# Two slots for the raw relative-position weights between ScalarE and VectorE

A Trainium2 kernel in raw Bass, reviewed for correctness before it was run.

## The reference

~~~python
import numpy as np
import jax
import jax.numpy as jnp
def _softmax(x, axis=-1):
    return jax.nn.softmax(x, axis=axis)
def _gelu(x):
    return jax.nn.gelu(x, approximate=True)
def _silu(x):
    return jax.nn.silu(x)
def _sigmoid(x):
    return jax.nn.sigmoid(x)
def _layernorm(x, axis=-1, eps=1e-05):
    m = jnp.mean(x, axis=axis, keepdims=True)
    v = jnp.var(x, axis=axis, keepdims=True)
    return (x - m) / jnp.sqrt(v + eps)
def _scatter_add(tgt, idx, src, axis=0):
    return tgt.at[idx].add(src)
def _segment_sum(src, seg, n):
    return jax.ops.segment_sum(src, seg, n)
kernel_name = 'mk_prb_d1_jaxref_r8_ee417d'
def setup_inputs(seed: int=0):
    np.random.seed(seed)
    _w = jnp.asarray
    def _L0_attn_setup():
        import jax, jax.numpy as jnp
        import numpy as np
        import math
        B, T, E, H, DQ, NB, MAXLEN = (4, 128, 128, 16, 64, 10, 128)
        NEG = -1000000000.0
        def _attn_forward(X, Wq, bq, Wk, Wv, Wproj, bproj, Wr, br, b_nd):
            b, t, e = X.shape
            maxlen = b_nd.shape[1]
            nb = b_nd.shape[0]
            h = H
            dq = Wq.shape[1] // h
            Q = (X @ Wq + bq).reshape(b, t, h, dq).transpose(0, 2, 1, 3)
            K = (X @ Wk).reshape(b, t, h, dq).transpose(0, 2, 1, 3)
            V = (X @ Wv).reshape(b, t, h, dq).transpose(0, 2, 1, 3)
            R = (X @ Wr + br).reshape(b, t, h, nb).transpose(0, 2, 1, 3)
            d = jnp.arange(t)[:, None] - jnp.arange(t)[None, :]
            valid = (d >= 0) & (d < maxlen)
            bias = jnp.where(valid, 0.0, NEG).astype(jnp.float32)
            D_ntT = jnp.where(valid[None, :, :], b_nd[:, jnp.clip(d, 0, maxlen - 1)], 0.0)
            extra = jnp.einsum('bhtn,ntp->bhtp', R, D_ntT)
            logits = jnp.einsum('bhtd,bhpd->bhtp', Q, K) / math.sqrt(dq) + bias + extra
            W = jax.nn.softmax(logits, axis=-1)
            A = jnp.einsum('bhtp,bhpd->bhtd', W, V)
            A = A.transpose(0, 2, 1, 3).reshape(b, t, h * dq)
            return A @ Wproj + bproj
        key = jax.random.key(seed)
        k = jax.random.split(key, 10)
        X = jax.random.normal(k[0], (B, T, E), jnp.float32)
        Wq = jax.random.normal(k[1], (E, H * DQ), jnp.float32) * (0.1 / math.sqrt(E))
        bq = jnp.zeros((H * DQ,), jnp.float32)
        Wk = jax.random.normal(k[2], (E, H * DQ), jnp.float32) * (0.2 / math.sqrt(E))
        Wv = jax.random.normal(k[3], (E, H * DQ), jnp.float32) * (1.0 / math.sqrt(E))
        Wproj = jax.random.normal(k[4], (H * DQ, E), jnp.float32) * (1.0 / math.sqrt(H * DQ))
        bproj = jnp.zeros((E,), jnp.float32)
        Wr = jax.random.normal(k[5], (E, H * NB), jnp.float32) * (0.1 / math.sqrt(E))
        br = jnp.zeros((H * NB,), jnp.float32)
        b_nd = jax.random.normal(k[6], (NB, MAXLEN), jnp.float32) * 0.2
        return dict(X=X, Wq=Wq, bq=bq, Wk=Wk, Wv=Wv, Wproj=Wproj, bproj=bproj, Wr=Wr, br=br, b_nd=b_nd)
    _L0_attn_in = _L0_attn_setup()
    def _L0_ffn_setup():
        import jax, jax.numpy as jnp
        import numpy as np
        TOP_K = 2
        key = jax.random.key(seed)
        ks = jax.random.split(key, 6)
        B, T, H, E, F = (2, 256, 128, 8, 512)
        s = 0.02
        return {'hidden_states': jax.random.normal(ks[0], (B, T, H), dtype=jnp.float32), 'router_w': jax.random.normal(ks[1], (E, H), dtype=jnp.float32) * s, 'w1': jax.random.normal(ks[2], (E, F, H), dtype=jnp.float32) * s, 'b1': jax.random.normal(ks[3], (E, F), dtype=jnp.float32) * s, 'w2': jax.random.normal(ks[4], (E, H, F), dtype=jnp.float32) * s, 'b2': jax.random.normal(ks[5], (E, H), dtype=jnp.float32) * s}
    _L0_ffn_in = _L0_ffn_setup()
    _d = {'L0_attn_X': _L0_attn_in['X'], 'L0_attn_Wq': _L0_attn_in['Wq'], 'L0_attn_bq': _L0_attn_in['bq'], 'L0_attn_Wk': _L0_attn_in['Wk'], 'L0_attn_Wv': _L0_attn_in['Wv'], 'L0_attn_Wproj': _L0_attn_in['Wproj'], 'L0_attn_bproj': _L0_attn_in['bproj'], 'L0_attn_Wr': _L0_attn_in['Wr'], 'L0_attn_br': _L0_attn_in['br'], 'L0_attn_b_nd': _L0_attn_in['b_nd'], 'L0_ffn_router_w': _L0_ffn_in['router_w'], 'L0_ffn_w1': _L0_ffn_in['w1'], 'L0_ffn_b1': _L0_ffn_in['b1'], 'L0_ffn_w2': _L0_ffn_in['w2'], 'L0_ffn_b2': _L0_ffn_in['b2']}
    _x0 = _d['L0_attn_X']
    _d['L0_attn_X'] = jax.random.normal(jax.random.fold_in(jax.random.key(seed), 1), (32, 256, 128), dtype=_x0.dtype)
    del _x0
    return _d
def reference(L0_attn_X, L0_attn_Wq, L0_attn_bq, L0_attn_Wk, L0_attn_Wv, L0_attn_Wproj, L0_attn_bproj, L0_attn_Wr, L0_attn_br, L0_attn_b_nd, L0_ffn_router_w, L0_ffn_w1, L0_ffn_b1, L0_ffn_w2, L0_ffn_b2):
    def _L0_attn_ref(X, Wq, bq, Wk, Wv, Wproj, bproj, Wr, br, b_nd):
        import jax, jax.numpy as jnp
        import numpy as np
        import math
        B, T, E, H, DQ, NB, MAXLEN = (4, 128, 128, 16, 64, 10, 128)
        NEG = -1000000000.0
        def _attn_forward(X, Wq, bq, Wk, Wv, Wproj, bproj, Wr, br, b_nd):
            b, t, e = X.shape
            maxlen = b_nd.shape[1]
            nb = b_nd.shape[0]
            h = H
            dq = Wq.shape[1] // h
            Q = (X @ Wq + bq).reshape(b, t, h, dq).transpose(0, 2, 1, 3)
            K = (X @ Wk).reshape(b, t, h, dq).transpose(0, 2, 1, 3)
            V = (X @ Wv).reshape(b, t, h, dq).transpose(0, 2, 1, 3)
            R = (X @ Wr + br).reshape(b, t, h, nb).transpose(0, 2, 1, 3)
            d = jnp.arange(t)[:, None] - jnp.arange(t)[None, :]
            valid = (d >= 0) & (d < maxlen)
            bias = jnp.where(valid, 0.0, NEG).astype(jnp.float32)
            D_ntT = jnp.where(valid[None, :, :], b_nd[:, jnp.clip(d, 0, maxlen - 1)], 0.0)
            extra = jnp.einsum('bhtn,ntp->bhtp', R, D_ntT)
            logits = jnp.einsum('bhtd,bhpd->bhtp', Q, K) / math.sqrt(dq) + bias + extra
            W = jax.nn.softmax(logits, axis=-1)
            A = jnp.einsum('bhtp,bhpd->bhtd', W, V)
            A = A.transpose(0, 2, 1, 3).reshape(b, t, h * dq)
            return A @ Wproj + bproj
        return _attn_forward(X, Wq, bq, Wk, Wv, Wproj, bproj, Wr, br, b_nd)
    def _L0_ffn_ref(hidden_states, router_w, w1, b1, w2, b2):
        import jax, jax.numpy as jnp
        import numpy as np
        TOP_K = 2
        x = hidden_states
        router_logits = jnp.einsum('bth,eh->bte', x, router_w)
        topk_values, topk_indices = jax.lax.top_k(router_logits, TOP_K)
        topk_weights = jax.nn.softmax(topk_values.astype(jnp.float32), axis=-1).astype(x.dtype)
        h1 = jnp.einsum('bth,efh->btef', x, w1) + b1
        h1 = jax.nn.gelu(h1, approximate=False)
        expert_outputs = jnp.einsum('btef,ehf->bteh', h1, w2) + b2
        gather_idx = topk_indices[..., None]
        topk_expert_outputs = jnp.take_along_axis(expert_outputs, gather_idx, axis=2)
        mixed_output = jnp.sum(topk_expert_outputs * topk_weights[..., None], axis=2)
        return mixed_output
    x = L0_attn_X
    xn = _layernorm(x, axis=-1)
    x = x + _L0_attn_ref(xn, L0_attn_Wq, L0_attn_bq, L0_attn_Wk, L0_attn_Wv, L0_attn_Wproj, L0_attn_bproj, L0_attn_Wr, L0_attn_br, L0_attn_b_nd) + _L0_ffn_ref(xn, L0_ffn_router_w, L0_ffn_w1, L0_ffn_b1, L0_ffn_w2, L0_ffn_b2)
    return x
_drawn_inputs = setup_inputs
def setup_inputs(seed=0):
    import zlib
    import numpy as np
    out = dict(_drawn_inputs(seed))
    spreads = {'L0_attn_bq': (0.0, 0.8), 'L0_attn_bproj': (0.0, 0.1), 'L0_attn_br': (0.0, 0.8)}
    factors = {'L0_attn_Wq': 8.0,
     'L0_attn_Wk': 8.0,
     'L0_attn_Wr': 6.967,
     'L0_attn_b_nd': 4.653,
     'L0_ffn_b1': 8.0,
     'L0_ffn_b2': 3.954}
    for name, (base, spread) in spreads.items():
        noise = np.random.default_rng([zlib.crc32(name.encode()), seed]).standard_normal(out[name].shape)
        drawn = base * np.exp(spread * noise) if base else spread * noise
        out[name] = jnp.asarray(drawn.astype(out[name].dtype))
    for name, factor in factors.items():
        out[name] = (out[name] * factor).astype(out[name].dtype)
    return out
~~~

## The kernel before

This version passed the check below.

Parts that the change does not touch are left out, as marked.

~~~python
from contextlib import ExitStack
import concourse.bass as bass
from concourse import mybir
ALU = mybir.AluOpType
ACT = mybir.ActivationFunctionType
AX_X = mybir.AxisListType.X
F32 = mybir.dt.float32
F32R = mybir.dt.float32r
U32 = mybir.dt.uint32
I32 = mybir.dt.int32
P = 128
BANK = 512
NEG = -1.0e9
BIG = 3.0e38
EPS = 1e-5
def at(start, size):
    return slice(start, start + size) if isinstance(start, int) else bass.ds(start, size)
def here(i, h, heads, start):
    return heads if h >= 0 else not isinstance(i, int) or i > start
def wait_from(engine, semaphore, value):
    if not isinstance(value, int) or value > 0:
        engine.wait_ge(semaphore, value)
# ... lines 23 to 29 left out
def build(nc, X, Wq, bq, Wk, Wv, Wproj, bproj, Wr, br, b_nd, router_w, w1, b1, w2, b2, out):
    B, T, E = X.shape
    NB, WIN = b_nd.shape
    H = Wr.shape[1] // NB
    DQ = Wq.shape[1] // H
    NX, FF, _ = w1.shape
    TILES = B * T // P
    PAIRS = H // 2
    FC = FF // P
    BLOCKS = B * T // BANK
    PER = BANK // P
    TOP = 2
    PLACES = (TOP * B * T - NX) // BANK + NX
    HALF = B // 2
    GROUPS = H // PER
    RS = 3 * PER * NB
    SCALE = 1.0 / float(DQ) ** 0.5
    QB = 4
    assert E == P and WIN == P and T == 2 * P and 2 * DQ == P and FC == 4 and NX == 8 and H == 16
    ctx = ExitStack()
    with ctx:
# ... lines 51 to 58 left out
        def sem(name):
            return ctx.enter_context(nc.semaphore(name))
# ... lines 61 to 63 left out
        wm_lo = sb("wm_lo", [P, H, P], F32R)
        wr_hi = sb("wr_hi", [P, GROUPS * RS], F32R)
        wr_lo = sb("wr_lo", [P, GROUPS * RS], F32R)
        basis = sb("basis", [RS, BANK], F32R)
        minus_low = sb("minus_low", [P, 1])
        wv_hi = sb("wv_hi", [P, H * DQ], F32R)
# ... lines 70 to 84 left out
        lg = sb("lg", [P, TILES, NX])
        zero = sb("zero", [P, BANK])
        small_at = top[0]
        lg2 = sb("lg2", [P, TILES, NX])
# ... lines 89 to 123 left out
        stats = sb("stats", [P, TILES, 6])
        mean = sb("mean", [P, TILES])
        var = sb("var", [P, TILES])
        std = sb("std", [P, TILES])
        rstd = sb("rstd", [P, TILES])
        lgT = sb("lgT", [NX, BANK])
        rw_r = sb("rw_r", [NX, E])
        b_r = sb("b_r", [NB, WIN])
        brev_hi = sb("brev_hi", [NB, WIN], F32R)
        brev_lo = sb("brev_lo", [NB, WIN], F32R)
        bT = sb("bT", [P, NB])
        b1_r = sb("b1_r", [NX * FC, P])
        bq_r = sb("bq_r", [PAIRS, P])
        bqT = sb("bqT", [P, PAIRS])
        br_r = sb("br_r", [H, NB])
        flip = sb("flip", [P, P])
        assert top[0] <= shared + NX * ROW1 * 4, (top[0] - shared, NX * ROW1 * 4)
        top[0] = shared
        w1b = sb("w1b", [P, 2, ROW1], F32R)
        w2b = sb("w2b", [P, 2, ROW2])
        placed = sb("placed", [P, 2, PER, E])
        xb_hi = sb("xb_hi", [P, 2, BANK], F32R)
        xb_lo = sb("xb_lo", [P, 2, BANK], F32R)
        hid = sb("hid", [P, 2, FC, BANK])
        yrow = sb("yrow", [P, 2, PER, E])
        experts_end = top[0]
        top[0] = shared
        extra = sb("extra", [P, H, 3 * P])
        val = sb("val", [P, 2, H * DQ])
        br_rep = sb("br_rep", [NB, H, P])
        gst = sb("gst", [P, 2, BANK])
        xg_hi = sb("xg_hi", [P, T], F32R)
        xg_lo = sb("xg_lo", [P, T], F32R)
        xq_hi = sb("xq_hi", [P, 2 * T], F32R)
        xq_lo = sb("xq_lo", [P, 2 * T], F32R)
        r_raw = sb("r_raw", [RS, BANK])
        r_hi = sb("r_hi", [RS, BANK], F32R)
        rT = sb("rT", [RS, 2, BANK], F32R)
        qry = sb("qry", [P, QB, P])
        qry_hi = sb("qry_hi", [P, QB, P], F32R)
        qry_lo = sb("qry_lo", [P, QB, P], F32R)
        logit = sb("logit", [P, 2, 3 * P])
        low = sb("low", [P, 2, 2])
        prob = sb("prob", [P, 4, 3 * P])
        total = sb("total", [P, 4, 2])
        inv = sb("inv", [P, 4, 2])
        probT = sb("probT", [P, 4, 3 * P])
        headT = sb("headT", [P, 2, T])
        fill = sb("fill", [P, H * P])
        xrow = sb("xrow", [P, PER, E])
        yget = sb("yget", [P, PER, TOP, E])
        at_now = sb("at_now", [P, PER, TOP], U32)
        gbias = sb("gbias", [P, H * P])
        assert top[0] - H * P * 4 - PER * TOP * 4 - (TOP + 1) * PER * E * 4 >= experts_end
        assert top[0] <= nc.sbuf_usable_end, top[0]
        ps = ctx.enter_context(nc.psum_tensor("ps", [P, 8, BANK], F32))
        ROW = 2 * P
        skew = nc.dram_tensor("skew", [2 * H * P * ROW], F32)
        xn_d = nc.dram_tensor("xn_d", [B * T, E], F32)
        x_place = nc.dram_tensor("x_place", [PLACES * BANK, E], F32)
        y_place = nc.dram_tensor("y_place", [PLACES * BANK, E], F32)
        w1_d = nc.dram_tensor("w1_d", [NX, P, ROW1], F32)
        w2_d = nc.dram_tensor("w2_d", [NX, P, ROW2], F32)
        def skew_rows(tile, head, count, first, size, pitch):
            return bass.AP(skew, (tile * H + head) * P * ROW + first,
                           [[pitch, P], [P * ROW, count], [1, size]])
        x_in = [sem(f"x_in{q}") for q in range(4)]
        small_in = sem("small_in")
        w2_in = sem("w2_in")
        w1_in = sem("w1_in")
        attn_in = sem("attn_in")
# ... lines 195 to 252 left out
        g_staged = sem("g_staged")
        r_copied = sem("r_copied")
        r_high = sem("r_high")
        r_made = sem("r_made")
        skew_out = [sem(f"skew_out{n}") for n in range(2)]
        skew_in = [sem(f"skew_in{u}") for u in range(2 * GROUPS)]
# ... lines 259 to 273 left out
        PREP = [("w2", NX, False), ("small", 5, False), ("wq", 2, False), ("wk", 2, False),
                ("brev", 1, False), ("qbias", 2, False), ("wm", 4, True), ("w1", NX, True)]
        FIRST, SPLITS_BEFORE = {}, []
        n = s = 0
        for name, count, split in PREP:
            FIRST[name] = n
            for _ in range(count):
                SPLITS_BEFORE.append(s)
                s += split
            n += count
        PREP_GROUPS, PREP_SPLITS = n, s
        RING = 4
        XT_BANK, LGT_BANK, LG_BANK = (4, 5), 6, 7
        H_BANK, Y_BANK, XB_BANK = (0, 1, 2, 3), (4, 5), (6, 7)
        Q_BANK, S_BANK, PT_BANK, HEAD_BANK, MISC_BANK, OUT_BANK = (0, 1), (2, 3), 4, 5, 6, 7
        UNITS = [(0, "v", 0, 0, 0), (1, "v", 0, 1, 0), (2, "g", 2, 1, 0), (3, "g", 3, 0, 0), (4, "g", 3, 1, 0),
                 (5, "v", 1, 0, 0), (6, "v", 1, 1, 0), (9, "r", 0, 0, 1), (10, "r", 1, 0, 1), (11, "g", 0, 0, 1),
                 (12, "g", 0, 1, 1), (13, "g", 1, 0, 1), (14, "g", 1, 1, 1), (15, "g", 2, 0, 1)]
        POSITIONS_OWN = [(g, t) for _, kind, g, t, ahead in UNITS if kind == "g" and not ahead]
        POSITIONS_AHEAD = [(g, t) for _, kind, g, t, ahead in UNITS if kind == "g" and ahead]
        START = [("r", k, 0) for k in range(2)] + [("g", g, t) for g, t in POSITIONS_AHEAD]
        LAG = 7
        MOVES = (5, 6, 8, 9, 11, 12, 14, 15)
        ADDS = (2, 4)
        LAST_OWN = 7
        G_UNITS = 2 * GROUPS
# ... lines 300 to 306 left out
        def _(sp):
# ... lines 308 to 334 left out
            sp.wait_ge(zero_made, 1)
            zero_v = bass.AP(zero, 0, [[BANK, P], [1, BANK]])
            for n in range(PLACES):
                sp.dma_start(bass.AP(x_place, n * BANK * E, [[BANK, P], [1, BANK]]), zero_v).then_inc(zeroed, 16)
            xn_v = xn_d[:, :].rearrange("(u p) e -> p u e", p=P)
            def keep_rows(k, u):
# ... lines 341 to 461 left out
        def _(pool):
# ... lines 463 to 475 left out
            pool.wait_ge(attn_in, 80)
            nc.gpsimd.tensor_scalar(wv_hi[:, :], wv_r[:, :], 1.0, 1.0, ALU.mult, ALU.mult).then_inc(wv_split, 1)
            pool.wait_ge(wv_split, 1)
            nc.gpsimd.tensor_tensor(wv_lo[:, :], wv_r[:, :], wv_hi[:, :].bitcast(F32), ALU.subtract).then_inc(wv_split, 1)
            pool.wait_ge(small_in, 112)
            with pool.Fori(0, BLOCKS) as k:
                wait_apart(pool, xn_made, k + 1, const_made)
                nc.gpsimd.tensor_tensor(acc[:, at(PER * k, PER), :], acc[:, at(PER * k, PER), :],
                                        bproj_bc[:, :].unsqueeze(1).broadcast_to([P, PER, E]),
                                        ALU.add).then_inc(bproj_added, 1)
            pool.wait_ge(prep_made, FIRST["brev"])
            nc.gpsimd.memset(ones[:, :], 1.0).then_inc(scan_const, 1)
# ... lines 488 to 497 left out
            def split_q(i):
                half = at((i % 2) * T, T)
                nc.gpsimd.tensor_copy(xq_hi[:, half], xnT[:, at(i * T, T)]).then_inc(xq_made, 1)
                wait_apart(pool, xq_made, 2 * i + 1, const_made)
                nc.gpsimd.tensor_tensor(xq_lo[:, half], xnT[:, at(i * T, T)], xq_hi[:, half].bitcast(F32),
                                        ALU.subtract).then_inc(xq_made, 1)
            table_x = x_place[:, :]
# ... lines 505 to 512 left out
            def sequence(i, way, start, heads=True, more=True):
                for j in range(H if heads else LAG):
                    h = j - 2
                    if here(i, h, heads, start):
                        wait_apart(pool, inv_made, i * H + h + 1, const_made)
                        nc.gpsimd.tensor_scalar(prob[:, h % 4, 0:P], prob[:, h % 4, 0:P], inv[:, h % 4, 0:1], 1.0,
                                                ALU.mult, ALU.mult).then_inc(norm_made, 1)
                        nc.gpsimd.tensor_scalar(prob[:, h % 4, P:], prob[:, h % 4, P:], inv[:, h % 4, 1:2], 1.0,
                                                ALU.mult, ALU.mult).then_inc(norm_made, 1)
                    if j == 2 and more:
                        wait_apart(pool, s_psum, i * H, const_made)
# ... lines 524 to 538 left out
            FORTH, BACK = "forth", "back"
# ... lines 540 to 551 left out
        def _(act):
            def prep_copy(g, dst, src, scale=1.0):
                act.wait_ge(prep_made, g + 1)
                nc.scalar.activation(dst, src, ACT.Copy, scale=scale).then_inc(prep_high, 1)
            def bank(g, parts=P, cols=BANK):
                return ps[0:parts, g % RING, 0:cols]
            g = FIRST["w2"]
# ... lines 559 to 569 left out
                              bank(FIRST[w] + k))
            prep_copy(FIRST["brev"], brev[:, :], bank(FIRST["brev"], NB, WIN), -1.0)
            for k in range(2):
                prep_copy(FIRST["qbias"] + k, qbias[:, k, :], bank(FIRST["qbias"] + k, P, PAIRS), -SCALE)
            for k in range(4):
                prep_copy(FIRST["wm"] + k, wm_heads(wm_hi, k), bank4(FIRST["wm"] + k), -SCALE)
            act.wait_ge(var_ready, 1)
            nc.scalar.activation(std[:, :], var[:, :], ACT.Sqrt).then_inc(std_ready, 1)
            for k in range(2):
                act.wait_ge(xnT_psum, k + 1)
                nc.scalar.copy(xnT[:, k * BANK:(k + 1) * BANK], ps[:, XT_BANK[k % 2], :]).then_inc(xnT_made, 1)
            with act.Fori(1, BLOCKS // 2) as kk:
                for u in range(2):
                    act.wait_ge(xnT_psum, 2 * kk + (u + 1))
                    nc.scalar.copy(xnT[:, at((2 * kk + u) * BANK, BANK)],
                                   ps[:, XT_BANK[u], :]).then_inc(xnT_made, 1)
            for u in range(2):
                act.wait_ge(xn_out[u], BLOCKS // 2 * 16)
            for e in range(NX):
                prep_copy(FIRST["w1"] + e, w1s[:, e, 0:FF], bank(FIRST["w1"] + e))
            act.wait_ge(route, 1)
            nc.scalar.activation(ex[:, :], m2[:, :], ACT.Exp).then_inc(route_exp, 1)
            for k in range(GROUPS):
                act.wait_ge(gb_psum, k + 1)
                nc.scalar.copy(gbias[:, k * BANK:(k + 1) * BANK], ps[:, k % 4, :]).then_inc(gb_made, 1)
            def values(count, half, tile):
                act.wait_ge(misc_psum, count + 1)
                nc.scalar.copy(val[:, tile, half * BANK:(half + 1) * BANK], ps[:, MISC_BANK, :]).then_inc(val_made, 1)
            def queries(i, h):
                act.wait_ge(q_psum, i * H + h + 1)
                wait_from(act, s_psum, i * H + h - QB + 1)
                for a, dst in enumerate((qry, qry_hi)):
                    ins = nc.scalar.activation(dst[:, h % QB, :], ps[:, Q_BANK[h % 2], a * P:(a + 1) * P],
                                               ACT.Identity, bias=qbias[:, h % 2, h // 2:h // 2 + 1])
                ins.then_inc(q_made, 1)
            def weights(count, before):
                act.wait_ge(misc_psum, count + 1)
                wait_from(act, r_made, before)
                nc.scalar.copy(r_raw[:, :], ps[0:RS, MISC_BANK, :]).then_inc(r_copied, 1)
            def sequence(i, start, heads=True, more=True):
                for j in range(H if heads else LAG):
                    if heads and (j + 1 < H or more):
                        queries(i if j + 1 < H else i + 1, (j + 1) % H)
                    for n, (slot, kind, half, tile, ahead) in enumerate(UNITS):
                        if slot == j and kind == "v" and heads and (more or not ahead):
                            wait_from(act, head_psum, (i + ahead - 1) * PAIRS + (half + 1) * PAIRS // 2)
                            values(len(START) + i * len(UNITS) + n, half, tile)
                        if slot == j and kind == "r" and heads and more:
                            weights(len(START) + i * len(UNITS) + n, (i + 1) * 2 + half)
                    h = j - 1
                    if here(i, h, heads, start):
                        act.wait_ge(logit_made, i * H + h + 1)
                        wait_from(act, pT_psum, i * H + h - 3)
                        for t, (a, b) in enumerate(((0, P), (P, 3 * P))):
                            nc.scalar.activation(prob[:, h % 4, a:b], logit[:, h % 2, a:b], ACT.Exp, scale=-1.0,
                                                 bias=low[:, h % 2, t:t + 1],
                                                 accum_out=total[:, h % 4, t:t + 1]).then_inc(prob_made, 1)
                    h = j - 5
                    if here(i, h, heads, start) and h % 2:
                        pair = h // 2
                        act.wait_ge(head_psum, i * PAIRS + (pair + 1))
                        wait_from(act, out_psum, i * PAIRS + (pair - 1))
                        nc.scalar.copy(headT[:, pair % 2, :], ps[:, HEAD_BANK, 0:T]).then_inc(head_made, 1)
            def experts(b, u, k):
                if not isinstance(b, int) or b + 1 < PLACES:
                    high_part(b + 1, 1 - u)
                for c in range(FC):
                    if c == 0:
                        wait_from(act, y_psum, b - 1)
                        act.wait_ge(w1b_in[u], 16 * k + 16)
                    act.wait_ge(hid_psum, b * FC + c + 1)
                    nc.scalar.activation(hid[:, u, c, :], ps[:, H_BANK[c], :], ACT.Gelu,
                                         bias=w1b[:, u, 2 * FF + c:2 * FF + c + 1].bitcast(F32)).then_inc(hid_made, 1)
            def high_part(b, u):
                act.wait_ge(xb_psum, b + 1)
                wait_from(act, hid_psum, (b - 1) * FC)
                nc.scalar.copy(xb_hi[:, u, :], ps[:, XB_BANK[u], :]).then_inc(xb_high, 1)
            for s0 in (0, HALF):
                s1 = s0 + HALF
                for k in range(2):
                    weights(s0 * len(UNITS) + k, s0 * 2 + k)
                queries(s0, 0)
                sequence(s0, s0)
                with act.Fori(s0 + 1, s1 - 1) as i:
                    sequence(i, s0)
                sequence(s1 - 1, s0, more=False)
                sequence(s1, s0, heads=False, more=False)
                if s0 == 0:
                    high_part(0, 0)
                    for b in range(3):
                        experts(b, b % 2, b // 2)
                    with act.Fori(2, PLACES // 2) as m:
                        experts(2 * m - 1, 1, m - 1)
                        experts(2 * m, 0, m)
                    for b in range(PLACES - 2, PLACES):
                        experts(b, b % 2, b // 2)
        @block.vector
        def _(dve):
            chain = [0]
            def link(ins):
                chain[0] += 1
                ins.then_inc(route_chain, 1)
                dve.wait_ge(route_chain, chain[0])
            GRP = 8
            for q in range(4):
                dve.wait_ge(x_in[q], 16)
                with dve.Fori(2 * q, 2 * q + 2) as s:
                    for n in range(GRP):
                        ins = nc.vector.bn_stats(stats[:, at(GRP * s + n, 1), :].rearrange("p a b -> p (a b)"),
                                                 acc[:, at(GRP * s + n, 1), :].rearrange("p a b -> p (a b)"))
                    ins.then_inc(stats_made, 1)
            dve.wait_ge(stats_made, TILES // GRP)
            mean_e, dev_e, mean_o, dev_o = (stats[:, :, n] for n in (1, 2, 4, 5))
            link(nc.vector.tensor_tensor(mean[:, :], mean_e, mean_o, ALU.add))
            link(nc.vector.tensor_scalar(mean[:, :], mean[:, :], 0.5, None, ALU.mult))
            link(nc.vector.tensor_tensor(std[:, :], mean_e, mean_o, ALU.subtract))
            link(nc.vector.scalar_tensor_tensor(out=std[:, :], in0=std[:, :], scalar=0.25, in1=std[:, :],
                                                op0=ALU.mult, op1=ALU.mult))
            link(nc.vector.tensor_tensor(var[:, :], dev_e, dev_o, ALU.add))
            link(nc.vector.scalar_tensor_tensor(out=var[:, :], in0=var[:, :], scalar=1.0 / E, in1=std[:, :],
                                                op0=ALU.mult, op1=ALU.add))
            nc.vector.tensor_scalar(var[:, :], var[:, :], EPS, None, ALU.add).then_inc(var_ready, 1)
            def low_part(g, dst, hi, src, scale):
                dve.wait_ge(prep_high, g + 1)
                nc.vector.scalar_tensor_tensor(out=dst, in0=src, scalar=scale, in1=hi, op0=ALU.mult,
                                               op1=ALU.subtract).then_inc(prep_low, 1)
            for k in range(4):
# ... lines 697 to 712 left out
            dve.wait_ge(rstd_ready, 1)
            def norm_block(k, u, half):
                wait_from(dve, xnT_psum, k - 1)
                wait_from(dve, xn_out[u], half * 16)
                for n in range(PER):
                    ins = nc.vector.tensor_scalar(
                        xn[:, u, n, :], acc[:, at(PER * k + n, 1), :].rearrange("p a b -> p (a b)"),
                        mean[:, at(PER * k + n, 1)], rstd[:, at(PER * k + n, 1)],
                        ALU.subtract, ALU.mult)
                ins.then_inc(xn_made, 1)
            def logits_T(k):
# ... lines 724 to 756 left out
            link(nc.vector.tensor_tensor(one2[:, :, :], lg[:, :, :], over(m1), ALU.is_equal))
            link(nc.vector.tensor_tensor(one2[:, :, :], one2[:, :, :], ranks, ALU.mult))
            link(nc.vector.tensor_reduce(r1[:, :], one2[:, :, :], AX_X, ALU.max))
            link(nc.vector.tensor_tensor(one1[:, :, :], one2[:, :, :], over(r1), ALU.is_equal))
            link(nc.vector.scalar_tensor_tensor(out=lg2[:, :, :], in0=one1[:, :, :], scalar=-BIG, in1=lg[:, :, :],
                                                op0=ALU.mult, op1=ALU.add))
            link(nc.vector.tensor_reduce(m2[:, :], lg2[:, :, :], AX_X, ALU.max))
            link(nc.vector.tensor_tensor(one2[:, :, :], lg2[:, :, :], over(m2), ALU.is_equal))
            link(nc.vector.tensor_tensor(one2[:, :, :], one2[:, :, :], ranks, ALU.mult))
            link(nc.vector.tensor_reduce(r1[:, :], one2[:, :, :], AX_X, ALU.max))
            link(nc.vector.tensor_tensor(one2[:, :, :], one2[:, :, :], over(r1), ALU.is_equal))
            nc.vector.tensor_tensor(m2[:, :], m2[:, :], m1[:, :], ALU.subtract).then_inc(route, 1)
            link(nc.vector.tensor_tensor(chosen[:, :, :], one1[:, :, :], one2[:, :, :], ALU.add))
            src, d = chosen, 1
            while d < TILES:
                dst = scan[0] if src is not scan[0] else scan[1]
                nc.vector.tensor_copy(dst[:, 0:d, :], src[:, 0:d, :])
                link(nc.vector.tensor_tensor(dst[:, d:, :], src[:, d:, :], src[:, 0:TILES - d, :], ALU.add))
                src, d = dst, 2 * d
            upto = src
# ... lines 777 to 779 left out
            link(nc.vector.tensor_copy(num[:, :], numi[:, :]))
            link(nc.vector.tensor_scalar(steps[:, :], num[:, 0:BLOCKS], float(BANK), None, ALU.mult))
            per_step = [P, NX, BLOCKS]
            link(nc.vector.tensor_tensor(over_by[:, :, :], counts[:, 1, :].unsqueeze(2).broadcast_to(per_step),
                                         steps[:, :].unsqueeze(1).broadcast_to(per_step), ALU.is_gt))
            link(nc.vector.tensor_reduce(nblk[:, :], over_by[:, :, :], AX_X, ALU.add))
            src, d = nblk, 1
            while d < NX:
                dst = ends[0] if src is not ends[0] else ends[1]
                nc.vector.tensor_copy(dst[:, 0:d], src[:, 0:d])
                link(nc.vector.tensor_tensor(dst[:, d:], src[:, d:], src[:, 0:NX - d], ALU.add))
                src, d = dst, 2 * d
            end = src
            per_block = [1, PLACES, NX]
            link(nc.vector.tensor_tensor(past[:, :, :], num[0:1, :].unsqueeze(2).broadcast_to(per_block),
                                         end[0:1, :].unsqueeze(1).broadcast_to(per_block), ALU.is_ge))
            link(nc.vector.tensor_reduce(owner_f[:, :], past[:, :, :], AX_X, ALU.add))
            link(nc.vector.tensor_scalar(owner[:, 0:PLACES], owner_f[:, :], float(NX - 1), None, ALU.min))
            link(nc.vector.tensor_tensor(first[:, :], end[:, :], nblk[:, :], ALU.subtract))
            link(nc.vector.scalar_tensor_tensor(out=first[:, :], in0=first[:, :], scalar=float(BANK),
                                                in1=counts[:, 0, :], op0=ALU.mult, op1=ALU.add))
            link(nc.vector.tensor_tensor(upto[:, :, :], upto[:, :, :], chosen[:, :, :], ALU.subtract))
            link(nc.vector.tensor_tensor(upto[:, :, :], upto[:, :, :], first[:, :].unsqueeze(1).broadcast_to(wide),
                                         ALU.add))
            for k, one in enumerate((one1, one2)):
                link(nc.vector.tensor_tensor(lg2[:, :, :], one[:, :, :], upto[:, :, :], ALU.mult))
                link(nc.vector.tensor_reduce(r1[:, :], lg2[:, :, :], AX_X, ALU.add))
                link(nc.vector.tensor_copy(place[:, :, k], r1[:, :]))
            dve.wait_ge(route_exp, 1)
            link(nc.vector.tensor_scalar(den[:, :], ex[:, :], 1.0, None, ALU.add))
            link(nc.vector.reciprocal(wtop[:, :, 0], den[:, :]))
            dve.wait_ge(bproj_added, BLOCKS)
            nc.vector.tensor_tensor(wtop[:, :, 1], ex[:, :], wtop[:, :, 0], ALU.mult).then_inc(route, 1)
            dve.wait_ge(route, 2)
            dve.wait_ge(w_stored, 32)
            nc.vector.tensor_copy(br_rep[:, :, :], brT[:, :].unsqueeze(2).broadcast_to([NB, H, P])).then_inc(rep_made, 1)
            def positions(count, i, g, t):
                dve.wait_ge(misc_psum, count + 1)
                wait_from(dve, skew_out[t], (i * GROUPS + g) * 16)
                nc.vector.tensor_tensor(gst[:, t, :], ps[:, MISC_BANK, :], gbias[:, g * BANK:(g + 1) * BANK],
                                        ALU.add).then_inc(g_staged, 1)
            def queries(i, h):
                dve.wait_ge(q_made, i * H + h + 1)
                nc.vector.scalar_tensor_tensor(out=qry_lo[:, h % QB, :], in0=ps[:, Q_BANK[h % 2], P:T],
                                               scalar=qbias[:, h % 2, h // 2:h // 2 + 1],
                                               in1=qry_hi[:, h % QB, :].bitcast(F32),
                                               op0=ALU.add, op1=ALU.subtract).then_inc(q_low, 1)
            def weights(count, before, k):
                dve.wait_ge(misc_psum, count + 1)
                dve.wait_ge(r_copied, before + 1)
                nc.vector.tensor_copy(r_hi[:, :], r_raw[:, :]).then_inc(r_high, 1)
                dve.wait_ge(r_high, before + 1)
                nc.vector.scalar_tensor_tensor(out=rT[:, k, :], in0=r_hi[:, :].bitcast(F32), scalar=minus_low[0:RS, :],
                                               in1=r_raw[:, :], op0=ALU.mult, op1=ALU.add).then_inc(r_made, 1)
            dve.wait_ge(gb_made, GROUPS)
            dve.wait_ge(mask_made, 2)
            def sequence(i, start, heads=True, more=True):
                for j in range(H if heads else LAG):
                    for n, (slot, kind, g, t, ahead) in enumerate(UNITS):
                        if slot == j and kind == "g" and heads and (more or not ahead):
                            positions(len(START) + i * len(UNITS) + n, i + ahead, g, t)
                        if slot + 1 == j and kind == "r" and heads and more:
                            weights(len(START) + i * len(UNITS) + n, (i + 1) * 2 + g, g)
                    h = j - 2
                    if here(i, h, heads, start):
                        dve.wait_ge(prob_made, 2 * (i * H + h + 1))
                        wait_from(dve, norm_made, 2 * (i * H + h - 3))
                        nc.vector.reciprocal(inv[:, h % 4, :], total[:, h % 4, :]).then_inc(inv_made, 1)
                    h = j - 1
                    if here(i, h, heads, start):
                        wait_apart(dve, s_psum, i * H + h + 1, const_made)
                        wait_apart(dve, prob_made, 2 * (i * H + h - 1), const_made)
                        if h >= 0 and h % PER == 0:
                            wait_apart(dve, skew_in[2 * (h // PER)], (i + 1) * 16, const_made)
                            dve.wait_ge(skew_in[2 * (h // PER) + 1], (i + 1) * 16)
                        for t, (a, b) in enumerate(((0, P), (P, 3 * P))):
                            ins = nc.vector.tensor_tensor_reduce(
                                out=logit[:, h % 2, a:b], in0=ps[:, S_BANK[h % 2], a:b], in1=extra[:, h % H, a:b],
                                scale=1.0, scalar=BIG, op0=ALU.add, op1=ALU.min, accum_out=low[:, h % 2, t:t + 1])
                        ins.then_inc(logit_made, 1)
                    if heads and (j + 1 < H or more):
                        queries(i if j + 1 < H else i + 1, (j + 1) % H)
                    h = j - 4
                    if here(i, h, heads, start):
                        dve.wait_ge(pT_psum, i * H + h + 1)
                        wait_from(dve, head_psum, i * PAIRS + (h // 2 - 1))
                        nc.vector.tensor_copy(probT[:, h % 4, :], ps[:, PT_BANK, 0:3 * P]).then_inc(pT_made, 1)
                    if j == LAG - 1 and here(i, -1, heads, start):
                        dve.wait_ge(out_psum, i * PAIRS)
                        x = acc[:, at(2 * (i - 1), 2), :]
                        nc.vector.tensor_tensor(x, ps[:, OUT_BANK, 0:2 * E].rearrange("p (t e) -> p t e", t=2), x,
                                                ALU.add).then_inc(attn_added, 1)
                    if j in ADDS and start == HALF and here(i, -1, heads, start) and heads:
                        add_rows(i - HALF - 1, ADDS.index(j), i - 1)
            def add_rows(n, k, done):
# ... lines 875 to 879 left out
                for t in range(PER):
                    x = acc[:, at(PER * n + t, 1), :].rearrange("p a b -> p (a b)")
                    ins = nc.vector.scalar_tensor_tensor(out=x, in0=yget[:, t, k, :],
                                                         scalar=wtop[:, at(PER * n + t, 1), k], in1=x,
                                                         op0=ALU.mult, op1=ALU.add)
                ins.then_inc(added, 1)
            def low_x(b, u):
# ... lines 887 to 890 left out
            def block_y(b, u, k):
                dve.wait_ge(y_psum, b + 1)
                wait_from(dve, y_out[u], k * 16)
                nc.vector.tensor_tensor(yrow[:, u, :, :], ps[:, Y_BANK[u], :].rearrange("p (t e) -> p t e", t=PER),
                                        w2b[:, u, FF:ROW2].unsqueeze(1).broadcast_to([P, PER, E]),
                                        ALU.add).then_inc(y_made, 1)
            def experts(b, u, k):
                if not isinstance(b, int) or b + 1 < PLACES:
# ... lines 899 to 901 left out
            for s0 in (0, HALF):
                s1 = s0 + HALF
                for n, (kind, g, t) in enumerate(START):
                    if kind == "g":
                        positions(s0 * len(UNITS) + n, s0, g, t)
                    else:
                        weights(s0 * len(UNITS) + n, s0 * 2 + g, g)
                queries(s0, 0)
                sequence(s0, s0)
# ... lines 911 to 927 left out
        def _(pe):
# ... lines 929 to 980 left out
            def router(k):
                pe.wait_ge(xnT_made, k + 1)
                wait_from(pe, lgT_made, k)
                nc.tensor.matmul(ps[0:NX, LGT_BANK, :], rwT[:, :], xnT[:, at(k * BANK, BANK)],
                                 start=True, stop=True).then_inc(lgT_psum, 1)
            def router_back(k):
# ... lines 987 to 1063 left out
            pe.wait_ge(basis_in, 3 * PER * 16)
            def unit(kind, n, tile, seq, values, weights, positions):
                wait_from(pe, val_made, values)
                wait_from(pe, r_copied, weights)
                wait_from(pe, g_staged, positions)
                if kind == "v":
                    rows, cols = slice(tile * P, (tile + 1) * P), slice(n * BANK, (n + 1) * BANK)
                    mm = product(ps[:, MISC_BANK, :], ((xg_hi[:, rows], xg_lo[:, rows]),
                                                       (wv_hi[:, cols], wv_lo[:, cols])))
                elif kind == "r":
                    x = at((seq % 2) * T, T)
                    for k in range(2):
                        cols = slice((2 * n + k) * RS, (2 * n + k + 1) * RS)
                        mm = product(ps[0:RS, MISC_BANK, k * T:(k + 1) * T], ((wr_hi[:, cols], wr_lo[:, cols]),
                                                                              (xq_hi[:, x], xq_lo[:, x])))
                else:
                    pe.wait_ge(r_made, 2 * seq + (n // 2 + 1))
                    a = n % 2 * T + tile * P
                    mm = nc.tensor.matmul(ps[:, MISC_BANK, :], rT[:, n // 2, a:a + P], basis[:, :],
                                          start=True, stop=True)
                mm.then_inc(misc_psum, 1)
# ... lines 1085 to 1089 left out
            def sequence(i, start, heads=True, more=True):
                n_v, n_r, n_g = 0, 2, len(START) - 2
                for j in range(H if heads else LAG):
                    if heads and (j + 1 < H or more):
                        queries(i if j + 1 < H else i + 1, (j + 1) % H)
                    for n, (slot, kind, k, t, ahead) in enumerate(UNITS):
                        if slot == j and heads and (more or not ahead):
                            if n == 0:
# ... lines 1098 to 1151 left out
            for s0 in (0, HALF):
                s1 = s0 + HALF
                pe.wait_ge(xq_made, 2 * s0 + 2)
                for n, (kind, k, t) in enumerate(START):
                    unit(kind, k, t, s0, s0 * 4, s0 * 2 + min(n, 2), s0 * G_UNITS + max(n - 2, 0))
                queries(s0, 0)
# ... lines 1158 to 1172 left out
_INS = ['L0_attn_X', 'L0_attn_Wq', 'L0_attn_bq', 'L0_attn_Wk', 'L0_attn_Wv', 'L0_attn_Wproj', 'L0_attn_bproj',
        'L0_attn_Wr', 'L0_attn_br', 'L0_attn_b_nd', 'L0_ffn_router_w', 'L0_ffn_w1', 'L0_ffn_b1', 'L0_ffn_w2', 'L0_ffn_b2']
_OUTS = [((32, 256, 128), 'float32')]
def kernel(**inputs):
# ... lines 1177 to 1182 left out
    for name in _INS:
        a = _np.ascontiguousarray(inputs[name])
        arrays[f"in_{name}_dram"] = a
        args.append(nc.dram_tensor(f"in_{name}_dram", a.shape, _mybir.dt.from_np(a.dtype), kind="ExternalInput").ap())
    for i, (shape, dtype) in enumerate(_OUTS):
        dt = _mybir.dt.from_np(_np.dtype(dtype))
        args.append(nc.dram_tensor(f"out_{i}_dram", shape, dt, kind="ExternalOutput").ap())
    build(nc, *args)
    r = _run(nc, [arrays], core_ids=[0])
    got = tuple(r.results[0][f"out_{i}_dram"] for i in range(len(_OUTS)))
    return got[0]
~~~

## The change

The per-sequence R weights leave PSUM through a ScalarE copy into `r_raw`. VectorE then splits them into a rounded part, `r_hi`, and a scaled combination, `rT`. The change gives `r_raw` two slots, chosen by the group index, and relaxes ScalarE's wait on `r_made` by one unit. ScalarE can then empty the shared PSUM bank for the second group while VectorE still splits the first, so TensorE gets `MISC_BANK` back sooner.

~~~diff
--- before.py
+++ after.py
@@ -155,9 +155,9 @@
         xg_hi = sb("xg_hi", [P, T], F32R)
         xg_lo = sb("xg_lo", [P, T], F32R)
         xq_hi = sb("xq_hi", [P, 2 * T], F32R)
         xq_lo = sb("xq_lo", [P, 2 * T], F32R)
-        r_raw = sb("r_raw", [RS, BANK])
+        r_raw = sb("r_raw", [RS, 2, BANK])
         r_hi = sb("r_hi", [RS, BANK], F32R)
         rT = sb("rT", [RS, 2, BANK], F32R)
         qry = sb("qry", [P, QB, P])
         qry_hi = sb("qry_hi", [P, QB, P], F32R)
@@ -601,12 +601,12 @@
                 for a, dst in enumerate((qry, qry_hi)):
                     ins = nc.scalar.activation(dst[:, h % QB, :], ps[:, Q_BANK[h % 2], a * P:(a + 1) * P],
                                                ACT.Identity, bias=qbias[:, h % 2, h // 2:h // 2 + 1])
                 ins.then_inc(q_made, 1)
-            def weights(count, before):
+            def weights(count, before, k):
                 act.wait_ge(misc_psum, count + 1)
-                wait_from(act, r_made, before)
-                nc.scalar.copy(r_raw[:, :], ps[0:RS, MISC_BANK, :]).then_inc(r_copied, 1)
+                wait_from(act, r_made, before - 1)
+                nc.scalar.copy(r_raw[:, k, :], ps[0:RS, MISC_BANK, :]).then_inc(r_copied, 1)
             def sequence(i, start, heads=True, more=True):
                 for j in range(H if heads else LAG):
                     if heads and (j + 1 < H or more):
                         queries(i if j + 1 < H else i + 1, (j + 1) % H)
@@ -614,9 +614,9 @@
                         if slot == j and kind == "v" and heads and (more or not ahead):
                             wait_from(act, head_psum, (i + ahead - 1) * PAIRS + (half + 1) * PAIRS // 2)
                             values(len(START) + i * len(UNITS) + n, half, tile)
                         if slot == j and kind == "r" and heads and more:
-                            weights(len(START) + i * len(UNITS) + n, (i + 1) * 2 + half)
+                            weights(len(START) + i * len(UNITS) + n, (i + 1) * 2 + half, half)
                     h = j - 1
                     if here(i, h, heads, start):
                         act.wait_ge(logit_made, i * H + h + 1)
                         wait_from(act, pT_psum, i * H + h - 3)
@@ -646,9 +646,9 @@
                 nc.scalar.copy(xb_hi[:, u, :], ps[:, XB_BANK[u], :]).then_inc(xb_high, 1)
             for s0 in (0, HALF):
                 s1 = s0 + HALF
                 for k in range(2):
-                    weights(s0 * len(UNITS) + k, s0 * 2 + k)
+                    weights(s0 * len(UNITS) + k, s0 * 2 + k, k)
                 queries(s0, 0)
                 sequence(s0, s0)
                 with act.Fori(s0 + 1, s1 - 1) as i:
                     sequence(i, s0)
@@ -826,12 +826,12 @@
                                                op0=ALU.add, op1=ALU.subtract).then_inc(q_low, 1)
             def weights(count, before, k):
                 dve.wait_ge(misc_psum, count + 1)
                 dve.wait_ge(r_copied, before + 1)
-                nc.vector.tensor_copy(r_hi[:, :], r_raw[:, :]).then_inc(r_high, 1)
+                nc.vector.tensor_copy(r_hi[:, :], r_raw[:, k, :]).then_inc(r_high, 1)
                 dve.wait_ge(r_high, before + 1)
                 nc.vector.scalar_tensor_tensor(out=rT[:, k, :], in0=r_hi[:, :].bitcast(F32), scalar=minus_low[0:RS, :],
-                                               in1=r_raw[:, :], op0=ALU.mult, op1=ALU.add).then_inc(r_made, 1)
+                                               in1=r_raw[:, k, :], op0=ALU.mult, op1=ALU.add).then_inc(r_made, 1)
             dve.wait_ge(gb_made, GROUPS)
             dve.wait_ge(mask_made, 2)
             def sequence(i, start, heads=True, more=True):
                 for j in range(H if heads else LAG):
~~~

## The check

The check is the build for the chip, then a run in the instruction-level simulator with its race detector on. The run must end, and the outputs must be finite and agree with the reference within bounds. The ways it can end:

A. it passes
B. a data race: two accesses to the same memory (SBUF, PSUM or DRAM) that nothing orders, a PSUM bank conflict among them
C. a semaphore race: a wait that different increments can meet, or an increment or clear that is not ordered with a wait and can change what the wait sees
D. deadlock or hang: instructions wait on each other for ever, whether the build finds the cycle, the simulator stops, or the run times out
E. NaN or inf turns up in an output or on the way
F. wrong values: finite, but they differ from the reference by more than the check allows
G. a read of memory that was never written or still holds another tile's data, or an access out of bounds
H. the build refuses the kernel: no space, an operand or instruction that the hardware rules do not allow, or a check of the builder such as low-precision accumulation
I. the chip stops the program with an error

## The review, before the run

**`r_raw` slots.** ScalarE writes `r_raw[:, k, :]` and VectorE reads it twice.
- Unit numbers are `s0 * 2 + k` at a start, with s0 = 0 or 16, and `(i + 1) * 2 + half` in a sequence. The slot is therefore the unit number mod 2 on both engines.
- Unit n overwrites the slot of unit n-2, whose last read raises `r_made` to n-1. `wait_from(act, r_made, before - 1)` asks for exactly that.
- Units 0 and 1 skip the wait, and their slots are fresh.
- The read after write is closed by `dve.wait_ge(r_copied, before + 1)`.

**`MISC_BANK`.** Only ScalarE reads the bank for an "r" unit. TensorE waits for `r_copied` before refilling it, with `s0 * 2 + min(n, 2)` at a start. The increments are unchanged, so this is safe.

**`rT`.** TensorE's "g" units wait for `r_made` directly, at `2 * seq + (n // 2 + 1)`. VectorE overwrites `rT[:, k, :]` only after `misc_psum` shows the new "r" unit. TensorE issues that unit after the earlier sequence's "g" units, so this is safe.

**`r_hi`, the place that deserves the least trust.** It still has one slot, `[RS, BANK]`. Unit n's `scalar_tensor_tensor` reads it and raises `r_made` to n+1. Unit n+1's `nc.vector.tensor_copy(r_hi[:, :], r_raw[:, k, :])` overwrites it.
- Before the change, the second instruction waited for `r_copied` at n+2. ScalarE raised that only after `r_made` had reached n+1. The detour through ScalarE proved that the earlier read of `r_hi` had finished.
- Now ScalarE's copy n+1 asks only for `r_made` at n, so that proof is gone.

Take the first START with s0 = 0.
- VectorE runs copy 0, waits for `r_high` at 1, and issues the split of unit 0.
- It then waits for `misc_psum` at 2 and `r_copied` at 2, and overwrites `r_hi`.
- TensorE's second "r" unit needs only `r_copied` at 1. ScalarE's second copy needs no `r_made` at all.
- Both waits can pass while the split of unit 0 is in flight. The `r_high` wait covers only the preceding tensor_copy.

The pattern recurs inside a sequence. Unit 0 runs at j = 10 and unit 1 opens j = 11. The waits between them are for `prob_made` (h = 8), `s_psum` (h = 9), `q_made` (h = 11) and `pT_psum` (h = 6). They trace to VectorE work from j = 9 or earlier, so none proves that this split completed.

Only VectorE program order remains. The kernel does not rely on that for read after write: it waits for `r_high` between two adjacent VectorE instructions and uses `link` throughout routing. The Trainium skill (VectorE page, on DRAIN) says the pipeline flush is no data-visibility fence. That measurement covers read after write; this hazard is write after read, which an in-order stream may tolerate. No visible line shows the detector accepting a same-engine overwrite without a semaphore. This is the main doubt.

**Space.** `r_raw` grows by 2048 bytes per partition. The attention overlay grows from about 105.6 KB to 107.6 KB. The `experts_end` assertion only gains margin. The `sbuf_usable_end` assertion depends on allocations left out, so a build refusal is possible.

**Semaphores and progress.** `r_copied` comes only from ScalarE, and `r_made` and `r_high` only from VectorE, each in program order. The one changed wait is weaker, so no new cycle appears.

**Shapes and numerics.** The slices remain `[RS, BANK]` and the arithmetic is unchanged. Each slot is fully written before it is read. If program order holds in the simulator, the values are the same.

Chances: A 32%, B 53%, C 2%, D 1%, E 1%, F 2%, G 1%, H 7%, I 1%.

Forecast: B

## The result

The version failed with a data race.

~~~text
RaceCondition: Single-core race (core 0)
WRITE(r_hi_140) without proper synchronization with prior op READ(r_hi_140) which is DVE instruction #241, but this WRITE is only synchronized with DVE instructions through #240.
Prior Instruction I-4174 : DVE TensorScalarPtr wait:S[r_high]>=1 out=[dt.float32r@rT_141_set:[[1024, 120], [1, 512]]] in=[dt.float32@r_hi_140_set:[[512, 120], [1, 512]], dt.float32@minus_low_56_set:[[1, 120], [1, 1]], dt.float32@r_raw_139_set:[[1024, 120], [1, 512]]] op0=AluOpType.mult reverse0=False op1=AluOpType.add reverse1=False apply_transpose=False is_tensor_scalar_addr=False is_scalar_tensor_tensor=True is_tensor_tensor_scan=False negate_second_output=False  update:S[r_made]++1
Current Instruction I-4177 : DVE TensorCopy wait:S[r_copied]>=2 out=[dt.float32r@r_hi_140_set:[[512, 120], [1, 512]]] in=[dt.float32@r_raw_139_set+512:[[1024, 120], [1, 512]]]  update:S[r_high]++1
~~~

## The repair

A later version passed the same check. Against the failing version:

~~~diff
--- before.py
+++ after.py
@@ -151,19 +151,19 @@
         extra = sb("extra", [P, H, 3 * P])
         val = sb("val", [P, 2, H * DQ])
         br_rep = sb("br_rep", [NB, H, P])
         gst = sb("gst", [P, 2, BANK])
         xg_hi = sb("xg_hi", [P, T], F32R)
         xg_lo = sb("xg_lo", [P, T], F32R)
         xq_hi = sb("xq_hi", [P, 2 * T], F32R)
         xq_lo = sb("xq_lo", [P, 2 * T], F32R)
         r_raw = sb("r_raw", [RS, 2, BANK])
-        r_hi = sb("r_hi", [RS, BANK], F32R)
+        r_hi = sb("r_hi", [RS, 2, BANK], F32R)
         rT = sb("rT", [RS, 2, BANK], F32R)
         qry = sb("qry", [P, QB, P])
         qry_hi = sb("qry_hi", [P, QB, P], F32R)
         qry_lo = sb("qry_lo", [P, QB, P], F32R)
         logit = sb("logit", [P, 2, 3 * P])
         low = sb("low", [P, 2, 2])
         prob = sb("prob", [P, 4, 3 * P])
         total = sb("total", [P, 4, 2])
         inv = sb("inv", [P, 4, 2])
@@ -821,21 +821,21 @@
             def queries(i, h):
                 dve.wait_ge(q_made, i * H + h + 1)
                 nc.vector.scalar_tensor_tensor(out=qry_lo[:, h % QB, :], in0=ps[:, Q_BANK[h % 2], P:T],
                                                scalar=qbias[:, h % 2, h // 2:h // 2 + 1],
                                                in1=qry_hi[:, h % QB, :].bitcast(F32),
                                                op0=ALU.add, op1=ALU.subtract).then_inc(q_low, 1)
             def weights(count, before, k):
                 dve.wait_ge(misc_psum, count + 1)
                 dve.wait_ge(r_copied, before + 1)
-                nc.vector.tensor_copy(r_hi[:, :], r_raw[:, k, :]).then_inc(r_high, 1)
+                nc.vector.tensor_copy(r_hi[:, k, :], r_raw[:, k, :]).then_inc(r_high, 1)
                 dve.wait_ge(r_high, before + 1)
-                nc.vector.scalar_tensor_tensor(out=rT[:, k, :], in0=r_hi[:, :].bitcast(F32), scalar=minus_low[0:RS, :],
+                nc.vector.scalar_tensor_tensor(out=rT[:, k, :], in0=r_hi[:, k, :].bitcast(F32), scalar=minus_low[0:RS, :],
                                                in1=r_raw[:, k, :], op0=ALU.mult, op1=ALU.add).then_inc(r_made, 1)
             dve.wait_ge(gb_made, GROUPS)
             dve.wait_ge(mask_made, 2)
             def sequence(i, start, heads=True, more=True):
                 for j in range(H if heads else LAG):
                     for n, (slot, kind, g, t, ahead) in enumerate(UNITS):
                         if slot == j and kind == "g" and heads and (more or not ahead):
                             positions(len(START) + i * len(UNITS) + n, i + ahead, g, t)
                         if slot + 1 == j and kind == "r" and heads and more:
~~~

## Which parts matter

Each of these was run through the same check:

- only the part of the repair at lines 160 to 160 (from `r_hi = sb("r_hi", [RS, BANK], F32R)`) of the failing version: was refused by the build ("AssertionError: tensor_copy free size mismatch: AP[0] has 1024 elements per partition, AP[1] has 512 elements per partition /   line 1190, in kernel: build(nc, *args) /   line 666, in build: @block.vector")
- only the part of the repair at lines 830 to 832 (from `nc.vector.tensor_copy(r_hi[:, :], r_raw[:, k, :]).then_inc(r_high, 1)`) of the failing version: was refused by the build ("IndexError: too many indices for AP: access pattern is 2-dimensional, but 3 were indexed /   line 1190, in kernel: build(nc, *args) /   line 666, in build: @block.vector")

## Why

**What the change removed.** `r_hi` has one slot, `[RS, BANK]`, used by every "r" unit. In VectorE's `weights`, `nc.vector.tensor_copy(r_hi[:, :], r_raw[:, k, :])` writes it. The following `scalar_tensor_tensor` reads it and raises `r_made`. The next unit's `tensor_copy` overwrites it.

Before the change, no line ordered that overwrite directly. The order came through ScalarE:
- Its copy for unit n+1 waited with `wait_from(act, r_made, before)`, where `before` is n+1, so unit n's split had completed.
- Only then did ScalarE raise `r_copied` to n+2, which VectorE awaits with `dve.wait_ge(r_copied, before + 1)`.

That one wait guarded `r_raw` and, through the round trip, `r_hi` as well. The change gave `r_raw` two slots and relaxed the wait to `before - 1`. This is right for `r_raw`, but `r_hi` kept one slot and lost its guard.

**How the message comes about.** The waits in the message identify the units. The prior instruction waits for `r_high` at 1, so it is the split of unit 0. The current one waits for `r_copied` at 2 and reads `r_raw` at offset 512, so it is the copy of unit 1. Both belong to the `START` list with `s0 = 0`.

1. VectorE copies unit 0 into `r_hi`, waits for `r_high` at 1, and issues the split, which is instruction #241.
2. ScalarE's copy of unit 1 has `before` = 1, so its wait value is 0 and `wait_from` emits nothing. It needs only `misc_psum` at 2.
3. `r_copied` can therefore reach 2 without the split having completed.
4. VectorE's copy of unit 1 writes `r_hi`. The wait on `r_high` is consistent with "synchronized with DVE instructions through #240", and no wait covers #241.

Each of the two instructions sits on VectorE. The detector did not accept program order alone as ordering this write after that read.

**The repair.** It declares `r_hi` as `[RS, 2, BANK]` and indexes it with `k` in the copy and in the split. Unit 1 now writes other bytes. The slot of unit n is next rewritten by unit n+2, whose `r_copied` wait follows a ScalarE copy that waited for `r_made` at n+1. That is the completion of unit n's split. The relaxed wait is thus exactly enough for two slots, so the repair cures the missing order and does not merely silence the check.

Both parts are needed. The declaration alone was refused by the build, with 1024 elements against 512. The indexing alone was refused as a third index on a two-dimensional pattern. These refusals show that the parts depend on each other; they say nothing more about the race.

Another cure would keep one slot and add `wait_from(dve, r_made, before)` ahead of the copy (not run).

**Not settled.** The message names one pair. The printed lines show nothing that orders the same overlap between the two "r" units inside `sequence`, but part of TensorE's `sequence` is left out, and no run reports that overlap separately. Nor is it shown whether the values would have been wrong.

## On a chip

Harm on a chip is not shown. The Trainium skill (page "VectorE: DVE Perf Modes") reports stale data for an unsynchronised read after write on VectorE, while this is a write after a read, which that measurement does not cover. The PSUM page calls VectorE's queue strict FIFO, so the checker may be stricter than the silicon here, but nothing shown settles it.

## The review in hindsight

The forecast was right, and so was the location. The deciding step was to ask what else the old wait had protected: "The detour through ScalarE proved that the earlier read of `r_hi` had finished." The review then worked it through for the first `START` with real counts. It noted that "ScalarE's second copy needs no `r_made` at all" and that the `r_high` wait covers only the preceding copy. The message has exactly those waits: `r_high` at 1 and `r_copied` at 2.

The open doubt was whether the detector accepts a same-engine overwrite on program order. The result settles it: it does not for this pair. The claim that the hazard recurs inside a sequence agrees with the printed lines, though part of TensorE's `sequence` is left out and no run tested it, and its list of waits is incomplete. It omits the `norm_made` and `head_psum` waits in the same trip, though by their counts these too concern earlier heads. The build refusal held open for space did not occur.

## What to carry to other kernels

When a change gives one buffer a second slot and relaxes a semaphore wait to match, list every other buffer whose reuse that wait ordered, including those reached only through another engine. A scratch buffer in the same chain needs as many slots as the relaxed wait allows units in flight, or a wait or an explicit drain that orders its reuse. Do not count program order on one engine as ordering an overwrite after a read: the race detector here refused it on VectorE.
